# A change to a kernel

A Trainium2 kernel in raw Bass. Each change is traced through the code before it is run; then its result is given, and at the end why.

## The inputs

From the reference program:

~~~python
kernel_name = 'mk_adaln_d1_jaxref_r4_22f9aa'
~~~

The reference program's inputs, by name, type and shape:

~~~text
L0_attn_x: float32 [2, 1024, 512]
L0_attn_Wq: float32 [512, 512]
L0_attn_Wk: float32 [32, 512]
L0_attn_Wv: float32 [32, 512]
L0_attn_Wo: float32 [512, 512]
L0_attn_w_pre: float32 [512]
L0_attn_w_qn: float32 [32]
L0_attn_w_kn: float32 [32]
L0_ffn_router_weight: float32 [64, 512]
L0_ffn_e_bias: float32 [64]
L0_ffn_w_gate: float32 [64, 512, 176]
L0_ffn_w_up: float32 [64, 512, 176]
L0_ffn_w_down: float32 [64, 176, 512]
L0_ffn_sh_gate: float32 [512, 176]
L0_ffn_sh_up: float32 [512, 176]
L0_ffn_sh_down: float32 [176, 512]
L0_c: float32 [2, 512]
L0_wmod: float32 [512, 3072]
~~~

## The kernel

This version passes the check below. Parts that the changes do not touch are left out, as marked.

~~~python
import concourse.bass as bass
from concourse import mybir
from contextlib import ExitStack
B, S, D = 2, 1024, 512
H, HD = 16, 32
P = 128
NTOK = B * S
TPB = S // P
NT = NTOK // P
KC = D // P
GH = 4
NG = H // GH
E, EI, TOPK, GROUPS, TOPG = 64, 176, 8, 8, 4
CAP = 2 * 1024 * TOPK // E
# ... lines 15 to 18 left out
EXTRA = CAP
IA = 112
IB = EI - IA
NSH = NTOK // CAP
FRONT = 6
LAST = FRONT + E
TPF = 2
NF = NT // TPF
# ... lines 27 to 36 left out
RT = 4
LANE = 32
X_LOADS = (0, 2), (2, 4), (4, 8), (8, 12), (12, 16)
ROUTES = ((0, 4), (4, 4), (8, 4), (12, 2), (14, 2))
NR = len(ROUTES)
# ... lines 42 to 45 left out
FIRST, END = -3, (NT + 2) * H + H // 2
# ... lines 47 to 53 left out
def build_program(nc, x, c_t, wmod, wq_t, wkv_t, wo_t, w_pre, w_qn, w_kn, router_t, e_bias,
# ... lines 55 to 59 left out
    h2_dram = nc.dram_tensor("h2_dram", [NTOK + EXTRA, D + E], f32).ap()
    acc_dram = [nc.dram_tensor(f"acc_dram{p}", [NTOK + EXTRA, D], f32).ap() for p in range(2)]
    rows_dram = nc.dram_tensor("rows_dram", [B, 4 * D], f32).ap()
    ctx = ExitStack()
    with ctx:
# ... lines 65 to 68 left out
        xres = sb(ctx, "xres", [P, NT, D])
        con = sb(ctx, "con", [P, NCONST])
        mods = sb(ctx, "mods", [P, 3, B, D])
        mcol = sb(ctx, "mcol", [P, 2, KC, B])
# ... lines 73 to 77 left out
        mhalf = sb(ctx, "mhalf", [P, NT + 1])
        token = sb(ctx, "token", [P, NT])
# ... lines 80 to 83 left out
        mv = sb(ctx, "mv", [P, NT, 2])
        ve = sb(ctx, "ve", [P, NT])
        rstd = sb(ctx, "rstd", [P, NT])
        center = sb(ctx, "center", [P, NT])
# ... lines 88 to 102 left out
        ct_s = sb(pre, "ct_s", [P, KC, B])
# ... lines 104 to 138 left out
        wts = sb(att, "wts", [P, RT, E])
# ... lines 140 to 143 left out
        h2 = sb(att, "h2", [P, 2, D])
        h2T = sb(att, "h2T", [P, KC, P])
        sq = sb(att, "sq", [P, H + 1, HD])
        kT = sb(att, "kT", [P, B, S], f32r)
        v_sb = sb(att, "v_sb", [P, B, TPB, HD])
# ... lines 149 to 172 left out
        gb = sb(moe, "gb", [P, B, D])
# ... lines 174 to 178 left out
        sh_d_hi, sh_d_lo = [None] * B, [None] * B
        sh_d_hi[0] = sb(moe, "sh_d_hi0", [P, 2, D], f32r)
        sh_d_lo[0] = sb(moe, "sh_d_lo0", [IA, D], f32r)
        sh_end = sb(moe, "sh_end", [P, NF // 2 * TPF * D - KC * 2 * EI - 5 * D])
        sh_gu_hi = sb(moe, "sh_gu_hi", [P, KC, 2 * EI], f32r)
        sh_gu_lo = sb(moe, "sh_gu_lo", [P, KC, 2 * EI], f32r)
        sh_d_hi[1] = sb(moe, "sh_d_hi1", [P, 2, D], f32r)
        sh_d_lo[1] = sb(moe, "sh_d_lo1", [IA, D], f32r)
# ... lines 187 to 229 left out
        s_h2_out = [sem(f"s_h2_out{p}") for p in range(2)]
        s_wts, s_wts_out = sem("s_wts"), sem("s_wts_out")
# ... lines 232 to 257 left out
        s_hot_row, s_hot_col, s_hot, s_place, s_found, s_slots = (sem("s_" + n) for n in (
            "hot_row", "hot_col", "hot", "place", "found", "slots"))
        s_T, s_xa, s_xd, s_gu, s_act, s_hidden, s_hh, s_hid, s_dn, s_ya, s_yd = (sem("s_e" + n) for n in (
            "T", "xa", "xd", "gu", "act", "hidden", "hh", "hid", "dn", "ya", "yd"))
        s_guh, s_gul, s_dh, s_dl, s_shh, s_shl, s_shg = (sem("s_" + n) for n in (
            "guh", "gul", "dh", "dl", "shh", "shl", "shg"))
# ... lines 264 to 279 left out
        SUM_BANK = dict(zip(range(SUMMED, NT), (2, 4, 3, 5, 6, 7, 0, 1)))
# ... lines 281 to 336 left out
        STATS = ((0, 2), (2, 4), (4, 8), (8, 12), (12, 16))
        STATS_AT = 10, 4 * H + 4, 8 * H + 4
        def route_of(t):
            return next(r for r, (begin, n) in enumerate(ROUTES) if begin <= t < begin + n)
        COUNTED, ROUTED = 23, 33
        def route_at(r, n):
            if r < 2:
                return (RT * r + 8) * H + 6 + n // 2 + (1 if n >= COUNTED else 0)
            begin = (NT, NT + 2)[r - 2] * H + (6, -2)[r - 2]
            return begin + n // 4 if n < COUNTED else begin + 7 + (n - COUNTED) // 4
        COUNT_AT = (NT // 2 + 1) * H + 1, (NT // 2 + 5) * H + 1, route_at(2, 0) + 6, route_at(3, 0) + 6
# ... lines 348 to 378 left out
        def stack_due(m):
            found = []
            for t in range(NT):
# ... lines 382 to 387 left out
        def due(m, part, steps=1):
            found = [(*divmod(m - AT[part] - n, H), n) for n in range(steps)]
            return [(t, n) for t, rest, n in found if rest == 0 and 0 <= t < NT]
# ... lines 391 to 405 left out
        def _(sp):
# ... lines 407 to 428 left out
            for n in range(4):
                sp.dma_start(rows_dram[:, n * D:(n + 1) * D], mod_rows[LANE * n:LANE * n + B, :]).then_inc(s_rows_out, 16)
            sp.wait_ge(s_rows_out, 64)
            for b in range(B):
                sp.dma_start(mods[:, :, b, :], rows_dram[b, 0:3 * D].rearrange("(n d) -> n d", d=D).unsqueeze(0)
                             .to_broadcast([P, 3, D])).then_inc(s_gates, 16)
            sp.wait_ge(s_zero, 1)
            def store_weights(r):
                sp.wait_ge(s_wts, r + 1)
                sp.dma_start(h2_dram[r * RT * P:(r + 1) * RT * P, D:D + E].rearrange("(t p) e -> p t e", p=P),
                             wts[:, :, :]).then_inc(s_wts_out, 16)
            zeros = h2[:, :, :].rearrange("p a n -> p (a n)")
            sp.dma_start(h2_dram[NTOK:NTOK + EXTRA, :].rearrange("(t p) n -> p t n", p=P),
                         zeros[:, 0:D + E].unsqueeze(1).to_broadcast([P, EXTRA // P, D + E])).then_inc(s_init, 16)
            for p in range(2):
                sp.dma_start(acc_dram[p].rearrange("(t p) n -> p t n", p=P),
                             zeros[:, 0:D].unsqueeze(1).to_broadcast([P, (NTOK + EXTRA) // P, D])).then_inc(s_init, 16)
            def load_shared(n, at):
                for p in range(2):
                    sp.wait_ge(s_h2_out[p], 16 * (n + 1))
                for h in range(HALVES):
                    sp.dma_start(xg[at % RING][:, h, 0:D], h2_dram[n * CAP + h * P:n * CAP + (h + 1) * P, 0:D])\
                      .then_inc(s_xg[at % RING], 16)
            for t in range(CT * CLOSE):
                if t == CT * (CLOSE - 1):
                    sp.wait_ge(s_mm, pieces_before(NT))
                    sp.wait_ge(s_sc, 2 * steps_before(CLOSE))
                    for b in range(B):
                        sp.dma_start(gb[:, b, :], rows_dram[b, 3 * D:4 * D].unsqueeze(0).to_broadcast([P, D])).then_inc(s_gb, 16)
                    sp.dma_start(sh_gu[:, :, :], sh_gate_up).then_inc(s_sh_w, 16)
                    sp.dma_start(sh_d[:, 0, :], sh_down[0:IA, :]).then_inc(s_sh_w, 16)
                    sp.dma_start(sh_d[0:IB, 1, :], sh_down[IA:EI, :]).then_inc(s_sh_w, 16)
                    for n in range(RING):
                        load_shared(n, n)
                sp.wait_ge(s_h2, t + 1)
                sp.dma_start(h2_dram[t * P:(t + 1) * P, 0:D], h2[:, t % 2, :]).then_inc(s_h2_out[t % 2], 16)
                if t % RT == 0 and t:
                    store_weights(t // RT - 1)
            def load_up(e, p):
                sp.dma_start(e_gu[p][:, :, :], gate_up[ds(e, 1), :, :, :].rearrange("a p c n -> p (a c) n"))\
                  .then_inc(s_wu[p], 16)
            def load_down(e, p):
                sp.dma_start(e_d[p][:, 0, :], w_down[ds(e, 1), 0:IA, :].rearrange("a i n -> (a i) n"))\
                  .then_inc(s_wd[p], 16)
                sp.dma_start(e_d[p][0:IB, 1, :], w_down[ds(e, 1), IA:EI, :].rearrange("a i n -> (a i) n"))\
                  .then_inc(s_wd[p], 16)
            sp.wait_ge(s_sc, 2 * steps_before(NCHUNK))
            sp.wait_ge(s_T, RING)
            load_shared(RING, RING)
            sp.wait_ge(s_pv, steps_before(NCHUNK) // 2)
            sp.wait_ge(s_at, NT)
            for p in range(2):
                load_up(p, p)
                load_down(p, p)
# ... lines 483 to 488 stand in the diff
                    sp.wait_ge(s_gul, e + 1)
                    load_up(e + 2, p)
                    sp.wait_ge(s_dl, e + 1)
                    load_down(e + 2, p)
            av = [acc_dram[p][0:NTOK, :].rearrange("(t p) n -> p t n", p=P) for p in range(2)]
            for n in range(FRONT, NSH):
                sp.wait_ge(s_T, n + E)
                load_shared(n, n + E)
            sp.wait_ge(s_added[0], 16 * HALVES * adds_before(E, 0))
            for c in range(NF):
                if c == NF // 2:
                    sp.wait_ge(s_gul, E)
                    sp.wait_ge(s_dl, E)
                sp.dma_start(first_part(c), av[0][:, TPF * c:TPF * c + TPF, :]).then_inc(s_acc_a[c], 16)
            sp.wait_ge(s_added[1], 16 * HALVES * adds_before(E, 1))
            for c in (*ON_PE, *ON_DVE):
                sp.dma_start(acc_b[:, c, :, :], av[1][:, TPF * c:TPF * c + TPF, :]).then_inc(s_acc_b[c], 16)
            ov = out.rearrange("(t p) n -> p t n", p=P)
            for c in STORE_ORDER:
                if c in ON_PE:
                    sp.wait_ge(s_copied, TPF * (c + 1) - SUMMED)
                else:
                    sp.wait_ge(s_fin, c + 1)
                sp.dma_start(ov[:, TPF * c:TPF * c + TPF, :], xres[:, TPF * c:TPF * c + TPF, :]).then_inc(s_out, 16)
            sp.wait_ge(s_out, 16 * NF)
        @block.gpsimd
        def _(pool):
            def inv_sqrt(dst, src, n):
                return pool.tensor_tensor(dst, src, mhalf[:, 0:n], ALU.pow)
            pool.memset(h2[:, :, :], 0.0).then_inc(s_zero, 1)
            def tiles_rstd(k):
                tiles = slice(*STATS[k])
                pool.wait_ge(s_var, k + 1)
                inv_sqrt(rstd[:, tiles], ve[:, tiles], STATS[k][1] - STATS[k][0])
                pool.drain()
                pool.tensor_tensor(center[:, tiles], center[:, tiles], rstd[:, tiles], ALU.mult).then_inc(s_rstd, 1)
            tiles_rstd(0)
            tiles_rstd(1)
            def head_rms(t):
                pool.wait_ge(s_ms, t + 1)
                inv_sqrt(rr[:, :], ms[:, :], H + 1).then_inc(s_rr, 1)
            def tile_rstd(t):
                slot = t % 2
                pool.wait_ge(s_var2, t + 1)
                inv_sqrt(rstd2[:, slot:slot + 1], ve2[:, slot:slot + 1], 1).then_inc(s_rstd2, 1)
            def causal(q, g, kt):
                n = step_of(q, g, kt)
                pool.wait_ge(s_exp, 2 * n + 2)
                at = first_query(q, kt)
                tile = probs[:, n % PROBS, :, at:at + P]
                pool.affine_select(out=tile, in_=tile, compare_op=ALU.is_ge, fill=0.0, base=0,
                                   pattern=[[0, GH], [1, P]], channel_multiplier=-1).then_inc(s_mask, 1)
            def row_rms(q):
                pool.wait_ge(s_oms, q + 1)
# ... lines 543 to 559 left out
            for p in range(2):
                pool.wait_ge(s_h2_out[p], 16 * (NT // 2))
            pool.wait_ge(s_slots, 1)
            pool.wait_ge(s_wts_out, 16 * NR)
            pool.wait_ge(s_init, 48)
            def gather(e):
                r = (e + FRONT) % RING
                pool.wait_ge(s_xd, e + FRONT - RING + 1)
                for h in range(HALVES):
                    at = e * HALVES + h
                    pool.indirect_dma_start(
                        out=xg[r][:, h, :], out_offset=None, in_=h2_dram,
                        in_offset=bass.IndirectOffsetOnAxis(ap=slots[:, at:at + 1], axis=0)).then_inc(s_eg[r], 16)
            def add_rows(e):
# ... lines 574 to 579 left out
                pool.wait_ge(s_ya, e + FRONT + 1)
                pool.wait_ge(s_yd, e + FRONT + 1)
# ... lines 582 to 593 left out
        def _(act):
# ... lines 595 to 601 left out
            act.activation(silu_c[:, :, 0:B], ct_s[:, :, :], ACT.Silu).then_inc(s_silu, 1)
# ... lines 603 to 627 left out
            def normalise(t):
                for k, (begin, _) in enumerate(STATS):
                    if t == begin:
# ... lines 631 to 697 left out
            def logits_out(t):
# ... lines 699 to 702 left out
                act.activation(ex[:, t - ROUTES[r][0], :], ps[:, tile_bank(t), 0:E], ACT.Exp, scale=-1.0).then_inc(s_ex, 1)
            def store_rows(t):
                act.wait_ge(s_h2, t + 1)
                act.dma_start(h2_dram[t * P:(t + 1) * P, 0:D], h2[:, t % 2, :]).then_inc(s_h2_out[t % 2], 16)
            def store_weights(r):
                begin, n = ROUTES[r]
                act.wait_ge(s_wts, r + 1)
                act.dma_start(h2_dram[begin * P:(begin + n) * P, D:D + E].rearrange("(t p) e -> p t e", p=P),
                              wts[:, 0:n, :]).then_inc(s_wts_out, 16)
            def weigh(t, half):
                act.wait_ge(s_hot_row, 2 * t + half + 1)
                part = hot_row[:, half, :, :]
                act.activation(part, part, ACT.Copy, scale=token[:, t:t + 1]).then_inc(s_hot, 1)
            flat = "p a n -> p (a n)"
            def shared_up_hi():
                act.wait_ge(s_sh_w, 48)
                act.activation(sh_gu_hi[:, :, :].rearrange(flat), sh_gu[:, :, :].rearrange(flat), ACT.Copy).then_inc(s_shh, 1)
            def shared_down_hi(b):
                act.wait_ge(s_shg, b + 1)
                act.activation(sh_d_hi[b][0:IA, 0, :], sh_gated[0:IA, 0, :], ACT.Copy)
                act.activation(sh_d_hi[b][0:IB, 1, :], sh_gated[0:IB, 1, :], ACT.Copy).then_inc(s_shh, 1)
            act.add_instruction(mybir.InstLoadActFuncSet(name=nc.get_next_instruction_name(), act_func_set_id=LN_EXP_SET))
            for m in range(FIRST * H, END):
# ... lines 726 to 752 left out
                for t in range(3 * RT):
                    for half in range(2):
                        if m == hot_at(t) + half:
                            weigh(t, half)
                if m == (NT + 1) * H:
                    shared_up_hi()
                for b in range(B):
                    if m == (NT + 1) * H + 3 + 3 * b:
                        shared_down_hi(b)
                if m == route_at(3, ROUTED - 1):
                    store_weights(3)
            def rows_hi(n, p):
                hold(act, s_gu, n + 1)
                act.wait_ge(s_T, n + 3)
                act.activation(x_hi[p][:, :, :].rearrange(flat), pair(0).rearrange(flat), ACT.Copy).then_inc(s_xa, 1)
            def gates(n, p):
                hold(act, s_hidden, n + 1)
                act.wait_ge(s_gu, n + 3)
                act.activation(gact_a[p][:, :], ps[0:IA, 2 + gate_bank(n, p), 0:CAP], ACT.Silu)
                act.activation(gact_b[p][:, :], ps[0:IB, 4 + gate_bank(n, p), 0:CAP], ACT.Silu).then_inc(s_act, 1)
            def hidden_hi(n, p):
                hold(act, s_dn, n + 1)
                act.wait_ge(s_hidden, n + 3)
                act.activation(hid_hi[p][0:IA, 0, :], hid[:, 0, :], ACT.Copy)
                for r in range(2):
                    last = act.activation(hid_hi[p][r * IB:(r + 1) * IB, 1, :], hid[0:IB, 1, :], ACT.Copy)
                last.then_inc(s_hh, 1)
            def split_down(hi, whole):
                act.activation(hi[0:IA, 0, :], whole[:, 0, :], ACT.Copy)
                return act.activation(hi[0:IB, 1, :], whole[0:IB, 1, :], ACT.Copy)
            def up_hi(e, p, loads):
                hold(act, s_gu, e + (FRONT + 1))
                hold(act, s_wu[p], loads * 16)
                act.activation(e_gu_hi[p][:, :, :].rearrange(flat), e_gu[p][:, :, :].rearrange(flat), ACT.Copy)\
                   .then_inc(s_guh, 1)
            def down_hi(e, p, loads):
                hold(act, s_dn, e + (FRONT + 1))
                hold(act, s_wd[p], loads * 32)
                split_down(e_d_hi[p], e_d[p]).then_inc(s_dh, 1)
            def step(n, p):
                gates(n + 1, 1 - p)
                rows_hi(n + 2, p)
                hidden_hi(n + 1, 1 - p)
            a, b = CT * CLOSE, CT * CLOSE + 1
            rows_hi(0, 0)
            for t in (12, 13):
                for half in range(2):
                    weigh(t, half)
            store_rows(a)
            rows_T(a)
            logits_out(a)
            gates(0, 0)
            rows_hi(1, 1)
            store_rows(b)
            rows_T(b)
# ... lines 808 to 819 stand in the diff
            down_hi(0, 0, 1)
            step(FRONT - 1, 1)
            def weighted(e, p):
                hold(act, s_yfree, e + 1)
                hold(act, s_dn, e + FRONT + 3)
                act.activation(y[p][:, 0, :], ps[:, 6, :], ACT.Copy,
                               scale=weight[:, ds(e * HALVES, 1)]).then_inc(s_ya, 1)
            with act.Fori(0, E // 2 - 1) as i:
                for p in range(2):
                    e = i * 2 + p
                    up_hi(e + 2, p, i + 2)
                    down_hi(e + 1, 1 - p, i + (1 + p))
                    step(e + FRONT, p)
                    weighted(e, p)
            down_hi(E - 1, 1, E // 2)
            for p in range(2):
                step(E - 2 + p + FRONT, p)
                weighted(E - 2 + p, p)
            gates(LAST + 1, 1)
            hidden_hi(LAST + 1, 1)
            for t in range(SUMMED, NT):
                act.wait_ge(s_sum, t - SUMMED + 1)
                act.activation(xtile(t), ps[:, SUM_BANK[t], :], ACT.Copy).then_inc(s_copied, 1)
        @block.tensor
        def _(pe):
            def keep_warm(place):
                for _ in range(WARM.get(place, 0)):
                    pe.matmul(ps[:, PV_BANK, :].rearrange("p (a k) -> p a k", k=P), ones_b[:, :], ones_b[:, :].unsqueeze(1).to_broadcast([P, 4, P]), start=True, stop=True)
            def turn_x(t):
                keep_warm(("turn_x", t))
                pe.wait_ge(s_xn, t + 1)
                if t:
                    pe.wait_ge(s_qk, t)
                for cc in range(KC):
                    last = pe.transpose(ps[:, T_BANK, cc * P:(cc + 1) * P], xn[:, cc * P:(cc + 1) * P], ident)
                last.then_inc(s_xT, 1)
            def project_kv(t, cc):
                if cc == 0:
                    keep_warm(("key_value", t))
                    pe.wait_ge(s_hT, t + 1)
                    if 2 <= t < STACK_IN_Z + 3:
                        pe.wait_ge(s_packT, t - 1)
                    if t >= STACK_IN_Z + 3:
                        pe.wait_ge(s_qT, (t - 2) * NG)
                last = pe.matmul(ps[:, T_BANK, 0:2 * HD], hT[:, cc, :], wkv[:, cc, :], start=(cc == 0),
                                 stop=(cc == KC - 1))
                if cc == KC - 1:
                    last.then_inc(s_kv, 1)
            def project_q(t, cc):
                if cc == 0:
                    keep_warm(("query", t))
                    pe.wait_ge(s_kve, t + 1)
                last = pe.matmul(ps[:, T_BANK, :], hT[:, cc, :], wq[:, cc, :], start=(cc == 0), stop=(cc == KC - 1))
                if cc == KC - 1:
                    last.then_inc(s_q, 1)
            def pack(t):
                keep_warm(("pack", t))
                pe.wait_ge(s_parts, t + 1)
                pe.wait_ge(s_hT, min(t + 3, NT))
                pe.wait_ge(s_qk, min(t + 2, NT))
# ... lines 880 to 907 left out
            def stack(t, q4):
                keep_warm(("stack", t))
                if q4 == 0:
# ... lines 911 to 914 left out
                    if t >= STACK_IN_Z:
                        pe.wait_ge(s_packT, min(t + 2, NT))
# ... lines 917 to 921 left out
            def scores(q, g, kt):
# ... lines 923 to 925 left out
                for pr in range(2):
                    if wide_units(2 * n + pr) >= 4:
                        pe.wait_ge(s_exp, 2 * n + pr - 3)
                    elif wide_units(2 * n + pr) >= 2:
                        pe.wait_ge(s_max, pieces_before(NT))
# ... lines 931 to 966 left out
            def out_project(t, half):
                q, j = divmod(t, CT)
                if half == 0 and j == 0:
                    pe.wait_ge(s_oms, q + 1)
                if half == 0 and t == CT * CLOSE - 1:
                    pe.wait_ge(s_qT, NT * NG)
                elif half == 0 and j and q < CLOSE:
                    pe.wait_ge(s_ex, t)
                for g in (2 * half, 2 * half + 1):
                    last = pe.matmul(ps[:, tile_bank(t), :], oT[:, q % 2, g, j * P:(j + 1) * P], wo[:, g, :], start=(g == 0),
                                     stop=(g == NG - 1))
                if half:
# ... lines 979 to 993 left out
            def count(r):
# ... lines 995 to 997 left out
                elif r == 2:
                    pe.wait_ge(s_qT, NT * NG)
# ... lines 1000 to 1002 left out
                else:
                    pe.wait_ge(s_ex, NT)
                for i in range(ROUTES[r][1]):
# ... lines 1006 to 1011 left out
            def place(t):
                pe.wait_ge(s_hot, 2 * t + 2)
                pe.wait_ge(s_hot_col, 2 * t + 2)
                pe.wait_ge(s_found, t)
                if t < 2 * RT:
                    pe.wait_ge((s_atd, s_ex, s_atd, s_atd)[t % RT], RT * (t // RT) + (6, 6, 7, 8)[t % RT])
                elif t == 2 * RT:
                    pe.wait_ge(s_posr, 3)
                elif t == CT * CLOSE - 2:
                    pe.wait_ge(s_posr, 4)
                for j in range(TOPK):
                    last = pe.matmul(place_bank(t), hot_row[:, j // 4, :, j % 4], hot_col[:, j // 4, :, j % 4], start=(j == 0), stop=(j == TOPK - 1))
                last.then_inc(s_place, 1)
            def modulation_rows(k):
                if k == 0:
                    for half in range(2):
                        pe.wait_ge(s_rows_in[half], 16)
# ... lines 1029 to 1054 left out
            for m in range(FIRST * H, END):
# ... lines 1056 to 1058 left out
                if 0 <= t < NT:
# ... lines 1060 to 1083 left out
                for tile in range(3 * RT):
                    if m == place_at(tile):
                        place(tile)
                for q in chunk_due(m, "gram"):
                    gram(q)
                for tile, half in tile_due(m, "project", 2):
                    out_project(tile, half)
# ... lines 1091 to 1119 left out
            def up_first(n, p, w_hi, w_lo):
                both, gate, upper = up_parts(n, p)
                pe.wait_ge(s_hidden, n + 2 if isinstance(n, int) and n < EARLY else n + 1)
                pe.wait_ge(s_xa, n + 1)
                for to in (both, gate):
                    for k in range(2):
                        products(to, k, p, w_hi, w_lo)
            def up_second(n, p, w_hi, w_lo):
                both, gate, upper = up_parts(n, p)
                pe.wait_ge(s_xd, n + 1)
                for to in (both, gate):
                    products(to, 2, p, w_hi, w_lo)
            def up_third(n, p, w_hi, w_lo):
                both, gate, upper = up_parts(n, p)
                for k in range(3):
                    last = products(upper, k, p, w_hi, w_lo)
                last.then_inc(s_gu, 1)
            def up(n, p, w_hi, w_lo):
                up_first(n, p, w_hi, w_lo)
                up_second(n, p, w_hi, w_lo)
                up_third(n, p, w_hi, w_lo)
            def down(n, p, w_hi, w_lo):
                pe.wait_ge(s_hid, n + 1)
                pe.wait_ge(s_ya, n)
                pe.wait_ge(s_yd, n)
                products = ((hid_hi[p][0:IA, 0, :], w_hi[0:IA, 0, :]), (hid_hi[p][:, 1, :], w_hi[:, 1, :]),
                            (hid_hi[p][0:IA, 0, :], w_lo[:, :]), (hid_lo[p][0:IA, 0, :], w_hi[0:IA, 0, :]),
                            (hid_lo[p][:, 1, :], w_hi[:, 1, :]))
                for h in range(HALVES):
                    for k, (left, w) in enumerate(products):
                        last = pe.matmul(ps[:, 6 + h, :], left[:, h * P:(h + 1) * P], w, start=(k == 0),
                                         stop=(k == len(products) - 1))
                last.then_inc(s_dn, 1)
            def down_last(n, p):
                w_hi, w_lo = sh_d_hi[B - 1], sh_d_lo[B - 1]
                pe.wait_ge(s_hid, n + E + 1)
                products = ((hid_hi[p][0:IA, 0, :], w_hi[0:IA, 0, :]), (hid_hi[p][:, 1, :], w_hi[:, 1, :]),
                            (hid_hi[p][0:IA, 0, :], w_lo[:, :]), (hid_lo[p][0:IA, 0, :], w_hi[0:IA, 0, :]),
                            (hid_lo[p][:, 1, :], w_hi[:, 1, :]))
                for h in range(HALVES):
                    for k, (left, w) in enumerate(products):
                        last = pe.matmul(ps[:, SUM_BANK[n * HALVES + h], :], left[:, h * P:(h + 1) * P], w, start=(k == 0), stop=False)
                last.then_inc(s_dn, 1)
            def turn_shared(n):
                turn_rows(n, n % RING, s_xg, n // RING + 1)
            a, b = CT * CLOSE, CT * CLOSE + 1
            turn_shared(0)
            pe.wait_ge(s_ex, a)
            gram(CLOSE)
            place(12)
            for t in (a, b):
                for half in range(2):
                    out_project(t, half)
            place(13)
            pe.wait_ge(s_shl, B)
            up_first(0, 0, sh_gu_hi, sh_gu_lo)
            turn(a)
            up_second(0, 0, sh_gu_hi, sh_gu_lo)
            logits(a)
            up_third(0, 0, sh_gu_hi, sh_gu_lo)
            turn_shared(1)
            turn(b)
            up_first(1, 1, sh_gu_hi, sh_gu_lo)
            logits(b)
            up_second(1, 1, sh_gu_hi, sh_gu_lo)
            up_third(1, 1, sh_gu_hi, sh_gu_lo)
            turn_shared(2)
            pe.wait_ge(s_found, 14)
            down(0, 0, sh_d_hi[0], sh_d_lo[0])
            up(2, 0, sh_gu_hi, sh_gu_lo)
# ... lines 1190 to 1201 stand in the diff
            def expert_down(e, p):
                pe.wait_ge(s_dl, e + 1)
                down(e + FRONT, p, e_d_hi[p], e_d_lo[p])
            def expert_step(e, k, loads):
                expert_up(e + 1, 1 - k % 2)
                turn_rows(e + (FRONT + 2), (k + FRONT + 2) % RING, s_eg, loads)
                expert_down(e, k % 2)
            pe.wait_ge(s_found, NT)
            up(FRONT - 1, 1, sh_gu_hi, sh_gu_lo)
            turn_rows(FRONT, FRONT % RING, s_eg, 1)
            down(FRONT - 2, 0, sh_d_hi[B - 1], sh_d_lo[B - 1])
            expert_up(0, 0)
            turn_rows(FRONT + 1, (FRONT + 1) % RING, s_eg, 1)
            down(FRONT - 1, 1, sh_d_hi[B - 1], sh_d_lo[B - 1])
            with pe.Fori(0, ROUNDS) as i:
                for k in range(ROUND):
                    expert_step(i * ROUND + k, k, i * (ROUND // RING) + ((k + 2) // RING + 1))
            for e in range(ROUNDS * ROUND, E - 2):
                expert_step(e, e % ROUND, (e + 2) // RING + 1)
            expert_up(E - 1, 1)
            turn_rows(LAST, LAST % RING, s_xg, FRONT // RING + 1)
            expert_down(E - 2, 0)
            up(LAST, 0, sh_gu_hi, sh_gu_lo)
            turn_rows(LAST + 1, (LAST + 1) % RING, s_xg, FRONT // RING + 1)
            expert_down(E - 1, 1)
            up(LAST + 1, 1, sh_gu_hi, sh_gu_lo)
            pe.wait_ge(s_ya, LAST)
            pe.wait_ge(s_yd, LAST)
            down_last(FRONT, 0)
            pe.wait_ge(s_xa, LAST + 2)
            pe.wait_ge(s_xd, LAST + 2)
            down_last(FRONT + 1, 1)
            def add_to(t, what, start, stop):
                return pe.matmul(ps[:, SUM_BANK[t], :], ident, what, start=start, stop=stop)
            pe.wait_ge(s_hidden, LAST + 4)
            for t in range(SUMMED, NT):
                add_to(t, xtile(t), t < FRONT * HALVES, False)
            for c in ON_PE:
                pe.wait_ge(s_gated_a, c - ON_PE[0] + 1)
                for k in range(TPF):
                    add_to(TPF * c + k, first_part(c)[:, k, :], False, False)
            for c in ON_PE:
                pe.wait_ge(s_gated_b, c - ON_PE[0] + 1)
                for k in range(TPF):
                    add_to(TPF * c + k, second_part(c)[:, k, :], False, True).then_inc(s_sum, 1)
        @block.vector
        def _(dve):
            dve.memset(ones_b[:, :], 1.0).then_inc(s_blank, 1)
            dve.memset(silu_c[:, :, :], 0.0).then_inc(s_blank, 1)
            dve.memset(kpad[:, :, :].bitcast(f32), 0.0)
            dve.memset(ones[:, :], 1.0)
            dve.memset(mhalf[:, :], -0.5)
            dve.memset(seen[:, :], 0.0)
            dve.memset(seen_b[:, :], 0.0)
            def tile_statistics(t):
                for c, (begin, _) in enumerate(X_LOADS):
                    if t == begin:
                        dve.wait_ge(s_x[c], 16)
                dve.bn_stats(st[:, t % 4, :], xres[:, t, :])
            def end_statistics(k):
                begin, end = STATS[k]
                dve.drain()
                for t in range(begin, end):
                    dve.bn_aggr(mv[:, t, :], st[:, t % 4, :])
                dve.drain()
                dve.tensor_scalar(center[:, begin:end], mv[:, begin:end, 0], -1.0, None, ALU.mult)
                dve.tensor_scalar(ve[:, begin:end], mv[:, begin:end, 1], LN_EPS, None, ALU.add).then_inc(s_var, 1)
# ... lines 1269 to 1287 left out
            dve.tensor_copy(mcol[:, :, :, :], ps[:, 0, 0:2 * P].rearrange("p (m c z) -> p m c z", m=2, c=KC)[:, :, :, 0:B])\
               .then_inc(s_modv, 1)
            statistics(1)
            def modulation_rows(n):
# ... lines 1292 to 1302 left out
                else:
                    dve.drain()
                    shift, scale = slice(LANE, LANE + B), slice(2 * LANE, 2 * LANE + B)
# ... lines 1306 to 1309 left out
            half = HD // 2
            def rotate(t, n):
                i = t % TPB
                shape = [P, H + 1, half]
# ... lines 1314 to 1319 left out
                elif n == 1:
# ... lines 1321 to 1323 left out
                    dve.tensor_tensor(t2[:, :, 0:half], qk[:, :, half:HD],
                                      sin[:, i, 0:half].unsqueeze(1).to_broadcast(shape), ALU.mult)
                    dve.tensor_tensor(t2[:, :, half:HD], qk[:, :, 0:half],
                                      sin[:, i, half:HD].unsqueeze(1).to_broadcast(shape), ALU.mult)
# ... lines 1328 to 1405 left out
            def shift(t):
# ... lines 1407 to 1411 left out
                if t >= 2:
                    dve.wait_ge(s_h2_out[slot], 16 * (t // 2))
# ... lines 1414 to 1420 left out
            def route(r, n):
                begin, size = ROUTES[r]
# ... lines 1423 to 1430 left out
                if n == 0:
                    dve.wait_ge(s_ex, begin + size)
# ... lines 1433 to 1479 left out
                elif n == 18:
                    if r:
                        dve.wait_ge(s_wts_out, 16 * r)
                    dve.tensor_tensor(wts[:, u, :], score[:, u, :], sel[:, u, :], ALU.mult)
                    dve.reduce_sum(selsum[:, :], sel[:, u, :].rearrange("p t e -> p e t"), AX.X)
                elif n == 19:
                    dve.reduce_sum(wsum[:, u], wts[:, u, :], AX.X)
# ... lines 1487 to 1491 left out
                elif n == 22:
                    dve.scalar_tensor_tensor(wts[:, u, :], wts[:, u, :], ROUTED_SCALE,
                                             wrec[:, u].unsqueeze(2).to_broadcast(all_e), ALU.mult, ALU.mult).then_inc(s_wts, 1)
# ... lines 1495 to 1518 left out
            def hot(t, half):
                begin = ROUTES[route_of(t)][0]
                js = slice(4 * half, 4 * half + 4)
                if half == 0:
# ... lines 1523 to 1527 left out
                for dst, src, done in ((hot_row, row16, s_hot_row), (hot_col, col16, s_hot_col)):
                    dve.tensor_tensor(dst[:, half, :, :], steps[:, :, :], src[:, t - begin, js].unsqueeze(1).to_broadcast([P, P, 4]),
# ... lines 1530 to 1552 left out
            def shared_up_lo():
                dve.wait_ge(s_shh, 1)
                lo_part(sh_gu_lo, sh_gu, sh_gu_hi)
            def shared_gated(b):
                if b == 0:
                    dve.wait_ge(s_gb, 16 * B)
# ... lines 1559 to 1561 left out
            def shared_down_lo(b):
                dve.wait_ge(s_shh, b + 2)
                dve.tensor_tensor(sh_d_lo[b][:, :], sh_gated[0:IA, 0, :], sh_d_hi[b][0:IA, 0, :].bitcast(f32), ALU.subtract)
                dve.tensor_tensor(sh_d_hi[b][IB:2 * IB, 1, :], sh_gated[0:IB, 1, :], sh_d_hi[b][0:IB, 1, :].bitcast(f32),
                                  ALU.subtract).then_inc(s_shl, 1)
            for m in range(FIRST * H, END):
# ... lines 1568 to 1570 left out
                if 0 <= t < NT:
# ... lines 1572 to 1578 left out
                for k, at in enumerate(STATS_AT, 2):
                    begin, end = STATS[k]
                    if at <= m < at + end - begin:
                        tile_statistics(begin + m - at)
                    if m == at + end - begin:
# ... lines 1584 to 1602 left out
                if m == (NT + 1) * H + 1:
                    shared_up_lo()
                for b in range(B):
                    if m == (NT + 1) * H + 2 + 3 * b:
                        shared_gated(b)
                    if m == (NT + 1) * H + 4 + 3 * b:
                        shared_down_lo(b)
                for r in range(NR - 1):
                    for n in range(ROUTED):
                        if m == route_at(r, n):
                            route(r, n)
            def rows_lo(n, p):
                dve.wait_ge(s_xa, n + 1)
                lo_part(x_lo[p], pair(0), x_hi[p]).then_inc(s_xd, 1)
            def hidden(n, p):
                dve.wait_ge(s_hh, n)
                dve.wait_ge(s_act, n + 1)
                bank = gate_bank(n, p)
                dve.tensor_tensor(hid[:, 0, :], gact_a[p][:, :], ps[0:IA, 2 + bank, CAP:2 * CAP], ALU.mult)
                dve.tensor_tensor(hid[0:IB, 1, :], gact_b[p][:, :], ps[IB:2 * IB, 4 + bank, 0:CAP], ALU.mult)\
                   .then_inc(s_hidden, 1)
            def hidden_lo(n, p):
                dve.wait_ge(s_hh, n + 1)
                dve.tensor_tensor(hid_lo[p][0:IA, 0, :], hid[:, 0, :], hid_hi[p][0:IA, 0, :].bitcast(f32), ALU.subtract)
                dve.tensor_tensor(hid_lo[p][0:IB, 1, :], hid[0:IB, 1, :], hid_hi[p][0:IB, 1, :].bitcast(f32), ALU.subtract)\
                   .then_inc(s_hid, 1)
                dve.drain()
            def up_lo(e, p):
                dve.wait_ge(s_guh, e + 1)
                lo_part(e_gu_lo[p], e_gu[p], e_gu_hi[p]).then_inc(s_gul, 1)
            def down_lo(e, p):
                dve.wait_ge(s_dh, e + 1)
                dve.tensor_tensor(e_d_lo[p][:, :], e_d[p][:, 0, :], e_d_hi[p][0:IA, 0, :].bitcast(f32), ALU.subtract)
                dve.tensor_tensor(e_d_hi[p][IB:2 * IB, 1, :], e_d[p][0:IB, 1, :], e_d_hi[p][0:IB, 1, :].bitcast(f32),
                                  ALU.subtract)\
                   .then_inc(s_dl, 1)
            def take_weights(e, r):
                dve.wait_ge(s_xa, e + (FRONT + 1))
                dve.tensor_copy(weight[:, ds(e * HALVES, HALVES)], xg[r][:, :, ds(e + D, 1)].rearrange("p h a -> p (h a)"))
            def step(n, p, expert=None, r=None):
                hidden(n + 1, 1 - p)
                if expert is not None:
                    take_weights(expert, r)
                rows_lo(n + 2, p)
                hidden_lo(n + 1, 1 - p)
            def shared_out(n, at):
                dve.wait_ge(s_dn, at + 3)
                for h, done in enumerate((s_ya, s_yd)):
                    xt = xtile(n * HALVES + h)
                    dve.tensor_tensor(xt, xt, ps[:, 6 + h, :], ALU.add).then_inc(done, 1)
                dve.drain()
            a, b = CT * CLOSE, CT * CLOSE + 1
            divide(CLOSE, NG - 1)
            rows_lo(0, 0)
            hot(12, 0)
            hot(12, 1)
            mean_square(CLOSE)
            dve.drain()
            for p in range(2):
                dve.memset(hid_lo[p][IB:2 * IB, 1, :].bitcast(f32), 0.0)
            dve.drain()
            dve.sem_inc(s_hidden, 2)
            collect(12)
            hot(13, 0)
            hot(13, 1)
            residual(a, 0)
            residual(a, 1)
            residual(b, 0)
            shift(a)
            residual(b, 1)
            shift(b)
            collect(13)
            hidden(0, 0)
            rows_lo(1, 1)
            hidden_lo(0, 0)
            for n in range(10):
                route(4, n)
            step(0, 0)
# ... lines 1681 to 1709 stand in the diff
            shared_out(FRONT - 2, FRONT - 2)
            up_lo(1, 1)
            down_lo(0, 0)
            step(FRONT - 1, 1, 1, (FRONT + 1) % RING)
            shared_out(FRONT - 1, FRONT - 1)
            def weighted(e, p):
                dve.wait_ge(s_yfree, e + 1)
                dve.wait_ge(s_dn, e + FRONT + 3)
                dve.tensor_scalar(y[p][:, 1, :], ps[:, 7, :], weight[:, ds(e * HALVES + 1, 1)], None,
                                  ALU.mult).then_inc(s_yd, 1)
            def expert_step(e, k):
                p = k % 2
                up_lo(e + 2, p)
                down_lo(e + 1, 1 - p)
                step(e + FRONT, p, e + 2, (k + FRONT + 2) % RING)
                weighted(e, p)
            def gated(c, arrived, part):
                dve.wait_ge(arrived[c], 16)
                return dve.tensor_tensor(part, part, gb[:, c // (NF // B), :].unsqueeze(1).to_broadcast([P, TPF, D]), ALU.mult)
            def add_gated(c, arrived, part):
                gated(c, arrived, part)
                dve.drain()
                xc = xres[:, TPF * c:TPF * c + TPF, :]
                return dve.tensor_tensor(xc, xc, part, ALU.add)
            with dve.Fori(0, ROUNDS) as i:
                for k in range(ROUND):
                    expert_step(i * ROUND + k, k)
            for e in range(ROUNDS * ROUND, E - 2):
                expert_step(e, e % ROUND)
            down_lo(E - 1, 1)
            step(LAST - 2, 0)
            weighted(E - 2, 0)
            add_gated(0, s_acc_a, first_part(0))
            step(LAST - 1, 1)
            weighted(E - 1, 1)
            add_gated(1, s_acc_a, first_part(1))
            hidden(LAST + 1, 1)
            hidden_lo(LAST + 1, 1)
            for c in ON_PE:
                gated(c, s_acc_a, first_part(c)).then_inc(s_gated_a, 1)
            add_gated(2, s_acc_a, first_part(2))
            add_gated(3, s_acc_a, first_part(3))
            for c in ON_PE:
                gated(c, s_acc_b, second_part(c)).then_inc(s_gated_b, 1)
            for c in ON_DVE:
                add_gated(c, s_acc_b, second_part(c)).then_inc(s_fin, 1)
def shape_constants(np):
    p = np.arange(P)
    con = np.zeros((P, NCONST), np.float32)
    con[:, C_ID:C_ID + P] = np.eye(P)
    masks = np.zeros((P, 2 * P), np.float32)
    masks[:, 0:P] = np.where(p[None, :] <= p[:, None], 0.0, -1e30)
    masks[:, P:2 * P] = p[:, None] < p[None, :]
    inv = np.float32(1.0) / np.float32(10000.0) ** (np.arange(0, HD, 2, dtype=np.float32) / np.float32(HD))
# ... lines 1764 to 1771 left out
    token = (np.arange(NT)[None, :] * P + p[:, None] + 1).astype(np.float32)
# ... lines 1773 to 1775 left out
def kernel(**inputs):
# ... lines 1777 to 1812 left out
    return r.results[0]["out"].reshape(B, S, D)
~~~

## The check

Each version is built for the chip and then run in the instruction-level simulator with its race detector on. The run must end, and the outputs must be finite and agree with the reference within bounds. A version can fail by a data race, a semaphore race, a deadlock, NaN or inf, wrong values, a read of memory that it has not written, or a refusal by the build. The simulator fills memory that was never written with NaN and refuses most reads of bytes that still belong to an earlier tile.

## Change 1, to the kernel above

~~~diff
--- before.py
+++ after.py
@@ -483,6 +483,10 @@
             for n in range(RING + 1, FRONT):
                 sp.wait_ge(s_T, n)
                 load_shared(n, n)
+            begin, n = ROUTES[NR - 1]
+            sp.wait_ge(s_wts, NR)
+            sp.dma_start(h2_dram[begin * P:(begin + n) * P, D:D + E].rearrange("(t p) e -> p t e", p=P),
+                         wts[:, 0:n, :]).then_inc(s_wts_out, 16)
             with sp.Fori(0, E // 2 - 1) as i:
                 for p in range(2):
                     e = i * 2 + p
@@ -808,12 +812,15 @@
             hidden_hi(0, 0)
             logits_out(b)
             step(0, 0)
-            store_weights(4)
-            for n in range(1, FRONT - 2):
-                step(n, n % 2)
-                if n <= 2:
-                    for half in range(2):
-                        weigh(13 + n, half)
+            step(1, 1)
+            gates(3, 1)
+            rows_hi(4, 0)
+            for half in range(2):
+                weigh(14, half)
+            hidden_hi(3, 1)
+            for half in range(2):
+                weigh(15, half)
+            step(3, 1)
             up_hi(0, 0, 1)
             step(FRONT - 2, 0)
             up_hi(1, 1, 1)
@@ -1190,12 +1197,17 @@
             count(4)
             turn_shared(3)
             down(1, 1, sh_d_hi[0], sh_d_lo[0])
+            up(3, 1, sh_gu_hi, sh_gu_lo)
+            turn_shared(4)
+            down(2, 0, sh_d_hi[0], sh_d_lo[0])
+            up_first(4, 0, sh_gu_hi, sh_gu_lo)
             pe.wait_ge(s_posr, 5)
-            for n in range(2, FRONT - 2):
-                up(n + 1, 1 - n % 2, sh_gu_hi, sh_gu_lo)
-                place(12 + n)
-                turn_shared(n + 2)
-                down(n, n % 2, sh_d_hi[n // (NSH // B)], sh_d_lo[n // (NSH // B)])
+            place(14)
+            up_second(4, 0, sh_gu_hi, sh_gu_lo)
+            up_third(4, 0, sh_gu_hi, sh_gu_lo)
+            turn_shared(5)
+            place(15)
+            down(3, 1, sh_d_hi[0], sh_d_lo[0])
             def expert_up(e, p):
                 pe.wait_ge(s_gul, e + 1)
                 up(e + FRONT, p, e_gu_hi[p], e_gu_lo[p])
@@ -1681,29 +1693,33 @@
             for n in range(10, 18):
                 route(4, n)
             shared_out(0, 0)
+            hidden(2, 0)
             for n in range(18, COUNTED):
                 route(4, n)
-            hidden(2, 0)
-            for n in range(COUNTED, ROUTED):
+            rows_lo(3, 1)
+            for n in range(COUNTED, 28):
                 route(4, n)
+            hidden_lo(2, 0)
+            shared_out(1, 1)
+            for n in range(28, ROUTED):
+                route(4, n)
+            hidden(3, 1)
             hot(14, 0)
             hot(14, 1)
-            rows_lo(3, 1)
-            hidden_lo(2, 0)
-            shared_out(1, 1)
-            hidden(3, 1)
+            rows_lo(4, 0)
+            shared_out(2, 2)
             collect(14)
             hot(15, 0)
             hot(15, 1)
-            rows_lo(4, 0)
             hidden_lo(3, 1)
-            shared_out(2, 2)
             hidden(4, 0)
             collect(15)
             finish_slots()
             rows_lo(5, 1)
             hidden_lo(4, 0)
             shared_out(3, 3)
+            for p in range(2):
+                dve.wait_ge(s_h2_out[p], 16 * (NT // 2))
             dve.wait_ge(s_wts_out, 16 * NR)
             up_lo(0, 0)
             step(FRONT - 2, 0, 0, FRONT % RING)
~~~

### Trace

1. The hunks, in order.
 - SP: after `load_shared(5, 5)` it waits `s_wts >= NR` and stores `wts[:, 0:n, :]` to `h2_dram` columns D:D+E, adding 16 to `s_wts_out`.
 - ACT: `store_weights(4)` goes. `step(2, 0)` is opened into gates(3), rows_hi(4), weigh(14), hidden_hi(3), then weigh(15) and `step(3, 1)`.
 - PE: up(3), turn(4), down(2) and up_first(4) move ahead of the `s_posr` wait. place(14) sits inside up(4), and turn(5) precedes place(15).
 - DVE: hidden, rows_lo, hidden_lo and shared_out move among the route(4) steps, and two `s_h2_out` waits are added before `up_lo(0, 0)`.

2. Constants. CAP = 256, NSH = 8, NR = 5. `t == CT * CLOSE - 2` carries the `s_posr` 4 wait of route 3 (tiles 12, 13), so CT*CLOSE = 14, a = 14, b = 15. The waits `s_T >= n` in load_shared fit RING = 3, with `s_T`, `s_gu`, `s_hidden` and `s_dn` starting two ahead (`dve.sem_inc(s_hidden, 2)` is printed; the others are inferred from the `n + 3` waits).

3. Is the `s_wts_out` total kept? SP's loop stores routes 0, 1, 2 at t = 4, 8, 12; ACT stores route 3; SP now stores route 4. That makes 5 * 16 = 80, which Pool and DVE await. `dve.wait_ge(s_wts_out, 16 * r)` at route(4, 18) needs 64, and the fifth store needs `s_wts` 5 from route(4, 22), which is later on DVE. No other increment can meet the 64. The addresses are rows 1792 to 2047, tiles 14 and 15, with `wts[:, 0:2, :]`: the same as the old call.

4. Can SP block there? It has already issued loads 0 to 5 and both experts' first loads. route(4, 22) now sits behind hidden(2), which needs gates(2) and up(2), hence rows 2. Load 2 precedes the new wait. The Fori loads wait on `s_gul` anyway, which DVE gives only after `s_wts_out` 80. No cycle closes through SP.

5. Does the moved store expose `wts` or `h2` to reuse of the att space? DVE's 80 wait still stands before `up_lo(0, 0)`. ACT's up_hi(0) never waited for completion of the old store either, so no ordering is lost there. The old fifth store was issued on ACT's queue behind store_rows(14) and (15); now it is not. The added `dve.wait_ge(s_h2_out[p], 16 * (NT // 2))` orders h2's last reads explicitly: eight tiles per slot give 128, with SP storing 0 to 13 and ACT 14 and 15. The count is reachable.

6. Deadlock walk, first part. PE down(0), up(2), count(4), turn(3), down(1). DVE: shared_out(0) needs down(0); hidden(2) needs `s_act` 3, hence up(2). Steps 18 to 22 follow. rows_lo(3) needs rows_hi(3), hence turn(3), which sits behind count(4). count(4)'s own waits are partly left out. What it counts comes from steps below COUNTED = 23, all now issued before rows_lo(3), so this order holds. hidden_lo(2) needs hidden_hi(2), which ACT does in `step(1, 1)`. shared_out(1) needs down(1): `s_hid` 2 and `s_ya` 1 are ready.

7. Middle part. PE up(3) needs `s_hidden` 5 (hidden(2)) and `s_xa`, `s_xd` 4. ACT gates(3) follows up(3), then DVE hidden(3) needs `s_act` 4 and `s_hh` 3. PE turn(4) feeds rows_hi(4), and DVE rows_lo(4) needs `s_xa` 5. weigh(14) needs `s_hot_row` 29 and 30, given by hot(14) before rows_lo(4). down(2) needs `s_hid` 3 and `s_ya` 2, both given. shared_out(2) needs down(2), which PE does ahead of place(14). up_first(4) needs `s_hidden` 6 and `s_xa` 5. place(14) then has `s_posr` 5, `s_hot` 30 and `s_found` 14. Progress continues.

8. Last part. collect(14) needs place(14); hot(15) follows. ACT hidden_hi(3) needs `s_hidden` 6, so hidden_lo(3) gets `s_hh` 4. up_second(4) needs `s_xd` 5, up_third(4) lets gates(4) go, and hidden(4) runs. turn(5) needs rows_lo(4); place(15) needs `s_hot` 32, and ACT's weigh(15) precedes `step(3, 1)`, waiting only on hot(15). down(3) needs `s_hid` 4 and `s_ya` 3. up(5) waits `s_found` 16 from collect(15), before which DVE needs nothing of PE beyond place(15). The chain ends.

9. Single-buffered `hid`: does any hidden(n+1) overwrite it before hidden_lo(n)? The order is hidden(2), hidden_lo(2), hidden(3), hidden_lo(3), hidden(4), hidden_lo(4). ACT's read is closed by `dve.wait_ge(s_hh, n)`, and each hidden_lo reads after a round trip through ACT, so the DVE read-after-write has its semaphore. Slots p: gates(3, 1), rows_hi(4, 0), hidden_hi(3, 1) are what step(2, 0) gave. down(2) and down(3) take `sh_d_hi[0]`, since 2//4 = 3//4 = 0.

10. PSUM: can up(3) now hit the bank of count(4) while DVE reads it? The definitions are left out. In the base, turn(3) and down(1) follow count(4) unguarded, excluding those banks. In the base place(14) lies between up(3) and its consumers, and up(4) follows place(14) without waiting for collect(14); so the printed order implies ups through 4 keep one pair of banks 2 to 5, with place in the other until `s_found` 16. The EARLY wait, `n + 2`, fits: up(4) waits for hidden(3). If count(4) shared the ups' pair it would have collided with gates(2) and hidden(2). place(14) inside up(4) is then in another bank and clears none of its `has_written` bits, as the Trainium skill's PSUM page states the clear per bank and quadrant.

11. A lost order: formerly place(15) preceded turn(5), so rows_hi(5), and hence ACT's up_hi(0), came after PE's reads of `hot_row` and `hot_col`. Now up_hi(0) holds `s_gu` 7 (up(4)) and follows rows_hi(5) and hidden_hi(4), none of which implies place(15). If `e_gu_hi[0]` lies over the hot buffers this is a race. Both allocations are left out, so it stays open rather than found. DVE's up_lo(0) comes after collect(15) and is safe.

12. Weighing. Counts, slots and the three-engine order all close, and the lost ACT-queue order is replaced by an explicit wait. The riskiest new access is SP's read of `wts`, closed by `sp.wait_ge(s_wts, NR)` before it and `dve.wait_ge(s_wts_out, 16 * NR)` after it. The residual doubt is step 11's overlay and the unseen banks. The forecast is a pass, with a data race as the likeliest alternative.

Verdict before the run: it passes the check (chance of passing: 77 in 100).

### Result

The version passed the check. It also gave the right result on a Trainium2 chip.

## Why change 1 passed

A near version failed with a data race:

~~~text
RaceCondition: Single-core race (core 0)
WRITE(e_gu_lo0) without proper synchronization with prior op READ(h2) that updates s_h2_out0 to 128, but this WRITE only waited on s_h2_out0 >= 112. The prior op is SDMA packets on HWDGE queue of Activation (qActDynamicHW) engines 0,1,2,3,4,5,6,7,8,9,10,11,12,13,14,15 (#9 on engine 0).
Prior Instruction I-3358 : ACT DMACopy wait:S[s_h2]>=15 out=[dt.float32@h2_dram_set+1032192:[[576, 128], [1, 512]]] in=[dt.float32@h2_set:[[1024, 128], [1, 512]]] queue=qActDynamicHW mode=Copy oob_is_err=True cce_op=AluOpType.bypass single_packet=False ant_dge_precooked=True  update:S[s_h2_out0]+=16
[cut]
~~~

From that version to this one:

~~~diff
--- before.py
+++ after.py
@@ -1719,4 +1719,6 @@
             hidden_lo(4, 0)
             shared_out(3, 3)
+            for p in range(2):
+                dve.wait_ge(s_h2_out[p], 16 * (NT // 2))
             dve.wait_ge(s_wts_out, 16 * NR)
             up_lo(0, 0)
~~~

The fragile place is the end of `h2`'s life. The message shows that `up_lo(0, 0)`'s destination `e_gu_lo0` reuses bytes that ACT's `store_rows(14)` reads: I-3358 waits `s_h2` 15, and its offset is 14 * 128 * 576 = 1032192.

In the kernel before the change, `store_weights(4)` ran on ACT's queue behind both row stores, so DVE's wait for `s_wts_out` 80 also covered their reads. The DMA page states that within one queue of one SDMA engine, when a later descriptor completes, an earlier one has finished reading. All these stores span 128 partitions, hence 16 engines.

Moving the fifth store to SP breaks that chain. `sp.wait_ge(s_wts, NR)` follows only DVE's routing, not ACT's row DMAs.

The near version's latest DVE wait on this semaphore was in `shift(14)`, `16 * (t // 2)` = 112, while I-3358 brings it to 128. The added `dve.wait_ge(s_h2_out[p], 16 * (NT // 2))` requires 128 on both slots before `up_lo(0, 0)`. The message names only slot 0. Slot 1's row store of tile 15 had the same gap, and whether its bytes are reused is not printed. The rule comes from the message together with the DMA page.

The trace in hindsight. The forecast was right. Step 5 decided it: it saw the fifth store leave ACT's queue and counted 128 on each slot, though without naming `e_gu_lo0` as the overlaying write.

Step 8 is false in "before which DVE needs nothing of PE beyond place(15)": `hidden(4, 0)` stands before `collect(15)` and waits `s_act` 5, so it needs gates(4) and up_third(4). PE issues that before place(15), so the chain still ends.

Step 10 is too broad in saying that the base's up(4) follows place(14) "without waiting for collect(14)": that holds for `up_first(4)`, but `up_second(4)` waits `s_xd` 5, which comes from `rows_lo(4)`, and the base's DVE issues that after `collect(14)`. `up_first(4)` alone carries the inference about the banks.

Step 12 ranks `wts` as riskiest; the near run shows that it was `h2`. Steps 2, 10 and 11 rested on left-out lines or inference, as did step 6's count(4) waits and step 8's turn(5). The pass settles the doubts about `e_gu_hi[0]` over the hot buffers and about the banks, for the checker.

To carry over. When a DMA moves to another issuing queue, list what its completion semaphore also covered through earlier DMAs on the old queue. Give each buffer reused afterwards its own wait at the full count.
